# A change to a kernel

A Trainium2 kernel in raw Bass. Each change is traced through the code before it is run; then its result is given, and at the end why.

## The inputs

From the reference program:

~~~python
kernel_name = 'mk_early_fusion_d1_tok_img768_r4_f5ef48'
~~~

The reference program's inputs, by name, type and shape:

~~~text
x: float32 [16, 3, 224, 224]
txt: float32 [16, 128, 192]
L0_tok_W: float32 [192, 768]
L0_tok_b: float32 [192]
L0_tok_class_token: float32 [1, 192]
L0_tok_pos_embed: float32 [197, 192]
L0_attn_W_qkv: float32 [192, 576]
L0_attn_b_qkv: float32 [576]
L0_ffn_Wg: float32 [128, 192]
L0_ffn_e_bias: float32 [128]
L0_ffn_W_gate_up: float32 [128, 192, 928]
L0_ffn_W_down: float32 [128, 464, 192]
L0_ffn_Wsg: float32 [192, 928]
L0_ffn_Wsu: float32 [192, 928]
L0_ffn_Wsd: float32 [928, 192]
~~~

## The kernel

This version passes the check below. Parts that the changes do not touch are left out, as marked.

~~~python
import math
from contextlib import ExitStack
import concourse.bass as bass
from concourse import mybir
F32 = mybir.dt.float32
F32R = mybir.dt.float32r
BF16 = mybir.dt.bfloat16
I32 = mybir.dt.int32
WIDTH_OF = {F32: 4, F32R: 4, I32: 4, BF16: 2}
ALU = mybir.AluOpType
ACT = mybir.ActivationFunctionType
B = 16
# ... lines 13 to 18 stand in the diff
TXT = 128
IMG = NPATCH + 1
S = IMG + TXT
SP = S + 1
T = B * S
TL = [128, 128, S - 256]
E = 128
K = 6
I = 464
IS = 928
CAP = 192
CH = CAP // 2
# ... lines 31 to 56 left out
MC = D + 2
QK_COLS = 2 * 128 + MC + 1
FIRST = 2 * QK_COLS + 4 * D
# ... lines 60 to 67 left out
ROUTED = -3.3e38
def wait(eng, sem, value):
    if isinstance(value, int) and value <= 0:
        return
    eng.wait_ge(sem, value)
def wait_apart(eng, passed, *waits):
    for sem, v in waits:
        if not isinstance(v, int) or v > 0:
            eng.wait_ge(sem, v)
            eng.sem_inc(passed, 1)
def by_turns(n):
    return bass.ds((n % 2) * 3, 3)
def build(nc, xp, txt, wtok, wgu, wdn, wsg, wsu, wsd, w_first, c_base, c_late,
# ... lines 81 to 84 left out
    with ExitStack() as ctx:
        def keep(name, shape, dt=F32):
            return ctx.enter_context(nc.sbuf_tensor(name, shape, dt))
        def sem(name):
            return ctx.enter_context(nc.semaphore(name))
        psum = [ctx.enter_context(nc.psum_tensor(f"bank{i}", [128, 512], F32)) for i in range(8)]
# ... lines 91 to 111 left out
        sb = Region(start).place
        images = Region(start)
        sb = images.place
        patches = sb("patches", [128, KC, 256])
        w_tok = sb("w_tok", [128, KC, D])
        raw_s = sb("raw_s", [128, 2 * IS])
        base = sb("base", [128, 4, D])
        txt2 = sb("txt2", [128, D])
        from_addend = images.at
        addend = sb("addend", [128, 2, D])
        raw_sd = sb("raw_sd", [128, FM, D])
        raw_sl = sb("raw_sl", [3 * LAST, D])
        first = sb("first", [128, FIRST])
# ... lines 125 to 133 left out
        q_A = sb("q_A", [128, S])
# ... lines 135 to 143 left out
        h0 = sb("h0", [128, 6, D])
        h1 = sb("h1", [128, 3, D])
# ... lines 146 to 164 left out
        for i, y, hiA, loA, st in ((1, y1, y1_hiA, y1_loA, y1_B), (2, y2, y2_hiA, y2_loA, y2_B)):
            norm.append(dict(
# ... lines 167 to 169 left out
                s_stats=sem(f"stats{i}_done"), s_mv=sem(f"mv{i}_ready"), s_ve=sem(f"ve{i}_ready"),
                s_pow=sem(f"pow{i}_ready"),
                s_rstd=sem(f"rstd{i}_ready"), s_y=sem(f"y{i}_ready"), s_T=sem(f"y{i}T_in_psum"),
                s_hi=sem(f"y{i}T_hi_ready"), s_lo=sem(f"y{i}T_split"), bankA=psum[5 if i == 1 else 3],
                bankB=psum[6 if i == 1 else 4]))
        n1, n2 = norm
        from_counts = images.at
        g_hi = sb("g_hi", [128, 2, E], F32R)
# ... lines 178 to 183 stand in the diff
            return first[0:rows, at:at + cols]
        wq_T = [first_part(k * QK_COLS, 2 * 128, 96) for k in range(2)]
        wk_T = [first_part(k * QK_COLS + 256, MC, 96) for k in range(2)]
        b_row = [first_part(k * QK_COLS + 256 + MC, 1, 96) for k in range(2)]
        raw_v = first_part(2 * QK_COLS, 2 * D).rearrange("p (h c) -> p h c", h=2)
        b_v = first_part(2 * QK_COLS + 2 * D, 2 * D).rearrange("p (t c) -> p t c", t=2)
# ... lines 190 to 195 left out
        sb = chunks.place
# ... lines 197 to 206 left out
        sb = experts.place
# ... lines 208 to 215 left out
        sb = weights_split.place
# ... lines 217 to 219 left out
        sb = lists.place
# ... lines 221 to 233 left out
        before = sb("before", [CH, 2])
        tok = sb("tok", [CH, 2])
        past = sb("past", [CH, 2])
        slot_no = sb("slot_no", [CH, 2])
        slot_tok = sb("slot_tok", [CH, LIST, 2], I32)
        get_idx = [sb(f"get_idx{p}", [CH, 2], I32) for p in range(2)]
        put_idx = sb("put_idx", [CH, 2], I32)
        x_rows = [sb(f"x_rows{p}", [CH, 2, YW]) for p in range(2)]
        w_slot = [sb(f"w_slot{p}", [CH, 2]) for p in range(2)]
# ... lines 243 to 258 stand in the diff
        keep_in = sem("keep_in")
        v_hi_set = sem("v_hi_set")
        m_set = sem("m_set")
        m_hi_set = sem("m_hi_set")
        g_hi_set = sem("g_hi_set")
        qv_lo_set = sem("qv_lo_set")
        late_set = sem("late_set")
        pool_set = sem("pool_set")
        patch_in = sem("patch_in")
        patch_1_in = sem("patch_1_in")
        t1_in = sem("t1_in")
        t2_in = sem("t2_in")
        tok_mm = sem("tok_mm")
        h0_ready = sem("h0_ready")
        h0_txt = sem("h0_txt")
# ... lines 274 to 282 left out
        h1_ready = sem("h1_ready")
# ... lines 284 to 308 left out
        gu_ps = psum[0:2]
        xT_ps, dn_ps, cnt_ps = psum[2], psum[3], psum[4]
        sg_ps, su_ps, sd_ps = psum[5], psum[6], psum[7]
        def up_banks(m, alone):
            if alone == PACKED:
                bank = psum[PACKED_BANKS[m]]
                return bank[:, 0:AHEAD[0][1]], bank[:, AHEAD[0][1]:2 * AHEAD[0][1]]
            return gu_ps if alone and m % 2 else (sg_ps, su_ps)
        def down_bank(t, alone):
            if t % 2:
                return psum[2] if alone == PACKED else dn_ps if alone else su_ps
            return sd_ps
        def count_bank(n):
            return psum[1] if isinstance(n, int) and n == B - 2 else ct_ps
# ... lines 323 to 369 left out
        def load_order(eng, n):
            return eng.value_load(order[0:1, bass.ds(n, 1)], min_val=0, max_val=E - 1)
# ... lines 372 to 374 left out
        def load_pairs(eng, n_act):
            return eng.value_load(tables[0:1, bass.ds(n_act, 1)], min_val=K // 2, max_val=E // 2)
        def load_first(eng, n_act):
            return eng.value_load(tables[0:1, bass.ds(n_act + TOGETHER, 1)], min_val=K // 2, max_val=BEHIND - 1)
        def load_more(eng, n_act):
            return eng.value_load(tables[0:1, bass.ds(n_act + MORE, 1)], min_val=0, max_val=E // 2 - BEHIND + 1)
        def arrivals(j, n, p, per):
            return j * per + ((n - p) // 2 + 1) * per
        def tiles_before(o):
            if isinstance(o, int) and o <= N_AHEAD:
                return sum(t for _, _, t in AHEAD[:o])
            return AHEAD_TILES + (o - N_AHEAD) * TILES
        with nc.Block() as block:
            @block.sync
            def _(sp):
                def load_patches(n):
# ... lines 391 to 399 stand in the diff
                    rows = acc[bass.ds(n * S, S), :]
                    sp.dma_start(rows[0:256, :].rearrange("(t p) c -> p t c", p=128), h1[:, 0:2, :]).then_inc(h1_out, 16)
                    sp.dma_start(rows[256:S, :], h1[0:TL[2], 2, :]).then_inc(h1_out, 16)
                def store_rows(buf, n, cols, out_sem):
                    rows = yw[bass.ds(n * S, S), cols]
                    sp.dma_start(rows[0:256, :].rearrange("(t p) c -> p t c", p=128), buf[:, 0:2, :]).then_inc(out_sem, 16)
                    sp.dma_start(rows[256:S, :], buf[0:TL[2], 2, :]).then_inc(out_sem, 16)
                def store_weights(n):
                    wait_apart(sp, passed, (w_ready, n + 1))
                    store_rows(w_rows, n, slice(D, YW), w_out)
                def store_counts(n):
                    wait_apart(sp, passed, (ct_ready, n + 1))
                    sp.dma_start(crow[:, bass.ds(n, 1), :].rearrange("e o t -> e (o t)"), countT[:, :]).then_inc(ct_out, 16)
                def store_normed(n):
                    wait_apart(sp, passed, (n2["s_y"], n + 1))
                    store_rows(y2, n, slice(0, D), y_out)
                    wait_apart(sp, passed, (n2["s_lo"], n + 1))
                    for big, own in ((all_hiA, n2["hiA"]), (all_loA, n2["loA"]), (all_B, n2["st"])):
                        sp.dma_start(big[:, bass.ds(n * S, S)].bitcast(F32), own[:, 0:S].bitcast(F32)).then_inc(big_out, 16)
# ... lines 419 to 432 stand in the diff
                sp.dma_start(ecol[:, :], c_ecol).then_inc(keep_in, 16)
                sp.dma_start(rest_row[:, :], c_rest).then_inc(rest_in, 16)
                sp.dma_start(raw_tables, c_tables).then_inc(tables_in, 16)
                sp.wait_ge(pool_set, 2)
                for h in range(2):
                    sp.dma_start(yw[T + h * CH:T + (h + 1) * CH, :], zero[:, :]).then_inc(pad_out, 16)
                    sp.dma_start(acc[T + h * CH:T + (h + 1) * CH, :], zero[:, 0:D]).then_inc(pad_out, 16)
                load_text(2)
                columns = ((wsg, slice(0, IS), 0), (wsu, slice(IS - LAST, IS), IS), (wsu, slice(0, IS - LAST), UP))
# ... lines 442 to 449 left out
                def step(n, shared=None):
                    store_residual(n)
                    if not isinstance(n, int) or n < B - 3:
                        load(n + 3)
                    if not isinstance(n, int) or n > 0:
# ... lines 455 to 458 left out
                    if not isinstance(n, int) or n > 0:
# ... lines 460 to 480 left out
                def load_counts(j, n, first=False):
                    if not first:
# ... lines 483 to 485 left out
                def load_weights(j, n, first=False):
                    if not first:
# ... lines 488 to 493 left out
                def load_down(j, n, first=False):
                    if not first:
# ... lines 496 to 522 left out
                with sp.Fori(first_k, BEHIND) as k:
                    rows = acc[bass.ds(k * WIDTH + BASE, WIDTH), :].rearrange("(t p) n -> p t n", p=128)
# ... lines 525 to 527 left out
                    for t in range(TILES):
                        wait_apart(sp, passed, (s_rows_ready, before_k + t + 1))
                        sp.dma_start(rows[:, t, :], s_rows[:, t, :]).then_inc(stored, 16)
                wait_apart(sp, passed, *[(x, pairs * m + a) for x, m, a in (
                    (raw_in[0], 48, 48), (raw_in[1], 48, 48), (down_in[0], 16, 16), (down_in[1], 16, 16),
                    (cr_in[0], 16, 32), (cr_in[1], 16, 32))])
                wait_apart(sp, passed, (stored, 16 * TILES * BEHIND + more_k * (16 * TILES)))
            def rstd_pool(pool, c, n):
                wait_apart(pool, passed, (c["s_mv"], n + 1))
                pool.tensor_scalar(c["ve"][:, :], c["mv"][:, :, 1], EPS, None, ALU.add)
                pool.tensor_scalar(c["below"][:, :], c["mv"][:, :, 0], -1.0, None, ALU.mult).then_inc(c["s_ve"], 1)
                wait_apart(pool, passed, (c["s_ve"], n + 1), (c["s_y"], n))
                pool.tensor_tensor(c["rstd"][:, :], c["ve"][:, :], half_neg[:, :], ALU.pow).then_inc(c["s_pow"], 1)
                wait_apart(pool, passed, (c["s_pow"], n + 1))
                pool.tensor_tensor(c["shift"][:, :], c["below"][:, :], c["rstd"][:, :], ALU.mult).then_inc(c["s_rstd"], 1)
            @block.gpsimd
            def _(pool):
                pool.memset(patches_1[:, :, 0:1], 0.0)
                pool.memset(patches_1[:, :, IMG:], 0.0)
                pool.memset(patches[:, :, 0:1], 0.0)
                pool.memset(patches[:, :, IMG:], 0.0).then_inc(pool_set, 1)
# ... lines 549 to 553 left out
                pool.memset(zero, 0.0)
                pool.memset(room[:, :], ABOVE)
                pool.memset(images_full[:, :], 0.0)
                pool.memset(ones[:, :], 1.0)
                pool.memset(choice[:, :, :], LOW)
                pool.memset(w_sum[:, :], 1.0)
# ... lines 560 to 575 stand in the diff
                with pool.Fori(2, B - 2) as i:
                    step(i)
                step(B - 2)
                step(B - 1)
                def get_tokens(j, n, first=False):
                    p = n % 2
                    waits = [(idx_ready, 2 * j + n + 1)]
                    if not first:
                        waits += [(xT_mm, 2 * j + n - 1), (wslot_ready, 2 * j + n - 1)]
                    wait_apart(pool, passed, *waits)
                    pool.tensor_copy(get_idx[p][:, :], slot_tok[:, bass.ds(2 * j + n, 1), :].rearrange("p o h -> p (o h)")
                                     ).then_inc(get_idx_ready, 1)
                    wait_apart(pool, passed, (get_idx_ready, 2 * j + n + 1))
                    for h in range(2):
                        pool.indirect_dma_start(x_rows[p][:, h, :], None, yw[:, :],
                                                bass.IndirectOffsetOnAxis(ap=get_idx[p][:, h:h + 1], axis=0)).then_inc(x_in[p], 16)
                def add_rows(j, n):
                    wait_apart(pool, passed, (added, PER_PAIR * j + 32 * n + ADDED_AHEAD))
                    pool.tensor_copy(put_idx[:, :], slot_tok[:, bass.ds(2 * j + n, 1), :].rearrange("p o h -> p (o h)")
                                     ).then_inc(put_idx_ready, 1)
                    wait_apart(pool, passed, (put_idx_ready, 2 * j + n + 1), (y_ready, 2 * j + n + 2))
                    for h in range(2):
                        pool.indirect_dma_start(acc[:, :], bass.IndirectOffsetOnAxis(ap=put_idx[:, h:h + 1], axis=0),
                                                y_rows[:, h, :], None, compute_op=ALU.add).then_inc(added, 16)
                def add_shared(o, so_far, row, width, tiles):
                    wait_apart(pool, passed, (added, so_far), (s_rows_ready, tiles_before(o) + tiles))
                    r = width // tiles
                    pool.dma_start(acc[bass.ds(row, width), :].rearrange("(t p) n -> p t n", p=r), s_rows[0:r, 0:tiles, :],
                                   accum_op=ALU.add).then_inc(added, 16)
# ... lines 605 to 616 left out
                with pool.Fori(0, pairs) as j:
                    add_rows(j, 0)
                    get_tokens(j, 3)
                    get_tokens(j, 4)
                    add_rows(j, 1)
                    row = pool.value_load(tables[0:1, bass.ds(j + ADD_TO, 1)], min_val=BASE, max_val=T + CAP)
                    add_shared(j + N_AHEAD, PER_PAIR * j + 64 + ADDED_AHEAD, row, WIDTH, TILES)
# ... lines 624 to 632 stand in the diff
                    ins = act.activation(qv_hi[:, h, 0:MC], m_ps[h][:, 0:MC], ACT.Copy)
                ins.then_inc(m_hi_set, 1)
                act.wait_ge(pool_set, 2)
                def turned(n):
                    act.wait_ge(n1["s_T"], n + 1)
                    wait(act, v_mm, n)
# ... lines 639 to 643 left out
                def split_hi(n):
                    act.wait_ge(n2["s_T"], n + 1)
                    wait(act, lg_mm, n)
                    wait(act, big_out, 48 * n)
                    act.activation(n2["hiA"][:, 0:S], n2["bankA"][:, 0:S], ACT.Copy)
                    act.activation(n2["st"][0:DB, 0:S], n2["bankB"][0:DB, 0:S], ACT.Copy).then_inc(n2["s_hi"], 1)
                def normed(c, h, n):
                    act.wait_ge(c["s_rstd"], n + 1)
                    wait(act, c["s_T"], n)
                    if c is n2:
                        wait(act, y_out, 32 * n)
                    for t in range(3):
                        r = TL[t]
                        ins = act.activation(c["y"][0:r, t, 0:D], h[0:r, t, :], ACT.Identity,
                                             bias=c["shift"][0:r, t:t + 1], scale=c["rstd"][0:r, t:t + 1])
                    ins.then_inc(c["s_y"], 1)
                def q_evac(n):
                    act.wait_ge(qk_mm, 2 * n + 1)
                    act.activation(q_A[:, :], qA_ps[:, 0:S], ACT.Identity, bias=b_q[:, 0:1]).then_inc(qk_ready, 1)
# ... lines 663 to 665 left out
                def sigmoid(n):
# ... lines 667 to 669 left out
                    act.activation(sig[0:TL[2], 2, :], lg_ps[0:TL[2], 2 * E:3 * E], ACT.Sigmoid).then_inc(sig_ready, 1)
                def weights(n):
                    act.wait_ge(winv_ready, n + 1)
                    wait(act, w_out, 32 * n)
                    for t in range(3):
                        r = TL[t]
                        ins = act.activation(w_rows[0:r, t, :], w_raw[0:r, t, :], ACT.Identity, scale=w_inv[0:r, t:t + 1])
                    ins.then_inc(w_ready, 1)
# ... lines 678 to 680 left out
                    wait(act, ct_out, 16 * n)
                    now, after = turns(n)
                    act.activation(countT[:, :], count_bank(n)[:, 0:SP], ACT.Relu, bias=now, scale=-1.0)
                    wait(act, full_ready, n - 1)
                    act.activation(after, count_bank(n)[:, SP - 1:SP], ACT.Identity, bias=now, scale=-1.0).then_inc(ct_ready, 1)
                def step(n, shared=None):
# ... lines 687 to 695 stand in the diff
                        shared()
                    split_hi(n)
                    if not isinstance(n, int) or n < B - 2:
                        normed(n1, h0[:, by_turns(n + 2), :], n + 2)
                    if not isinstance(n, int) or n > 0:
                        weights(n - 1)
                    sigmoid(n)
                def shared_hi(half, i):
                    act.wait_ge(s_in, 48 + 96 * half)
                    cols = bass.ds(i * PIECE, PIECE)
                    act.activation(s_hi[:, half, cols], raw_s[:, cols], ACT.Copy).then_inc(s_hi_set, 1)
                def shared_down_hi(i):
                    act.wait_ge(s_down_in, 64)
                    rows = bass.ds(i * 2, 2)
# ... lines 710 to 713 left out
                normed(n1, h0[:, by_turns(0), :], 0)
                turned(0)
                normed(n1, h0[:, by_turns(1), :], 1)
# ... lines 717 to 778 left out
                normed(n2, h1, last - 1)
# ... lines 780 to 784 left out
                act.wait_ge(h0_ready, B)
                act.wait_ge(tok_mm, B)
                s_silu(0, width, 0, PACKED)
                s_silu(0, width, 1, PACKED)
                normed(n2, h1, last)
# ... lines 790 to 887 left out
            def _(pe):
                def split_product(ps, a, w_hi, w_lo):
                    hiA, loA, st = a
                    passes = ((hiA, w_hi[0]), (hiA, w_lo[0]), (loA, w_hi[0]), (st, w_hi[1]), (st, w_lo[1]))
                    for i, (x, w) in enumerate(passes):
                        mm = pe.matmul(ps, x, w, start=i == 0, stop=i == 4)
                    return mm
                def tokens(n, t):
                    own = patches_1 if isinstance(n, int) and n == 1 else patches
                    if t == 0:
# ... lines 898 to 904 stand in the diff
                                       w_tok[:, c, :], start=c == 0, stop=c == KC - 1)
                    if t == 1:
                        mm.then_inc(tok_mm, 1)
                def turn(c, n, counted=None):
                    pe.wait_ge(c["s_y"], n + 1)
# ... lines 910 to 914 left out
                    for t in range(3):
                        r, o = TL[t], t * 128
                        pe.transpose(c["bankA"][:, o:o + r], c["y"][0:r, t, 0:DA], ident[0:r, 0:r])
                    for t in range(3):
                        r, o = TL[t], t * 128
                        mm = pe.transpose(c["bankB"][0:DB, o:o + r], c["y"][0:r, t, DA:D], ident[0:r, 0:r])
                    mm.then_inc(c["s_T"], 1)
                def query(n):
                    pe.wait_ge(y1_A_split, n + 1)
                    wait(pe, sc_ready, 3 * n)
                    for ps, cols in ((qA_ps, slice(0, 128)), (qB_ps, slice(128, MC))):
                        passes = ((n1["hiA"], qv_hi[:, 0, cols]), (n1["hiA"], qv_lo[:, 0, cols]), (n1["loA"], qv_hi[:, 0, cols]),
                                  (n1["st"], qv_hi[:, 1, cols]), (n1["st"], qv_lo[:, 1, cols]))
                        for i, (x, w) in enumerate(passes):
                            if i == 3 and ps is qA_ps:
                                pe.wait_ge(n1["s_lo"], n + 1)
                            mm = pe.matmul(ps, w, x[:, :], start=i == 0, stop=i == 4)
                        mm.then_inc(qk_mm, 1)
                def value(n):
                    wait(pe, h1_ready, n)
                    for t in range(3):
                        r, o = TL[t], t * 128
                        data = (n1["hiA"][:, o:o + r], n1["loA"][:, o:o + r], n1["st"][:, o:o + r])
                        ps = pv_ps[0:r, t * D:(t + 1) * D] if t < 2 else pv2_ps[0:r, 0:D]
                        mm = split_product(ps, data, [qv_hi[:, h, MC:MC + D] for h in range(2)],
                                           [qv_lo[:, h, MC:MC + D] for h in range(2)])
                    mm.then_inc(v_mm, 1)
                def score(n):
                    pe.wait_ge(qk_ready, 2 * n + 2)
                    for t in range(3):
                        r, o = TL[t], t * 128
                        pe.matmul(sc_ps[t][0:r, :], yT_A[:, o:o + r], q_A[:, o:S], start=True, stop=False)
                        pe.matmul(sc_ps[t][0:r, :], yT_B[:, o:o + r], q_B[:, o:S], start=False, stop=True).then_inc(sc_mm, 1)
                def attend(n):
                    pe.wait_ge(v_ready, n + 1)
                    for t in range(3):
                        pe.wait_ge(sc_ready, 3 * n + t + 1)
                        for q in range(t, 3):
                            r = TL[q]
                            ps = pv_ps[0:r, q * D:(q + 1) * D] if q < 2 else pv2_ps[0:r, 0:D]
                            c = SOFF[t] + (q - t) * 128
                            mm = pe.matmul(ps, scores[0:TL[t], c:c + r], v_sb[0:TL[t], t, :], start=t == 0, stop=t == q)
                    mm.then_inc(pv_mm, 1)
                def logits(n):
                    pe.wait_ge(n2["s_lo"], n + 1)
                    for t in range(3):
                        r, o = TL[t], t * 128
                        data = (n2["hiA"][:, o:o + r], n2["loA"][:, o:o + r], n2["st"][:, o:o + r])
                        mm = split_product(lg_ps[0:r, t * E:(t + 1) * E], data, [g_hi[:, h, :] for h in range(2)],
                                           [g_lo[:, h, :] for h in range(2)])
                    mm.then_inc(lg_mm, 1)
                def running_counts(n):
                    pe.wait_ge(chosen_ready, n + 1)
                    for t in range(3):
                        o = t * 128
                        mm = pe.matmul(count_bank(n)[:, o:SP], chosen[0:TL[t], t, :], cum[0:TL[t], t, o:SP], start=t == 0, stop=t == 2)
                    mm.then_inc(ct_mm, 1)
                def step(n):
                    more = not isinstance(n, int) or n < B - 1
                    ahead = not isinstance(n, int) or n < B - 2
                    if more:
                        turn(n1, n + 1)
                    begun = isinstance(n, int) and n == 0
                    if ahead:
                        tokens(n + 2, 1 if begun else 0)
                    if more:
                        query(n + 1)
                        value(n + 1)
                    if ahead and not begun:
                        tokens(n + 2, 1)
                    if not isinstance(n, int) or n > 0:
# ... lines 986 to 1000 stand in the diff
                for i, cols in enumerate((slice(0, 128), slice(128, MC))):
                    for k in range(2):
                        mm = pe.matmul(bias_ps[0:cols.stop - cols.start, i:i + 1], wk_T[k][:, cols], b_row[k],
                                       start=k == 0, stop=k == 1)
                mm.then_inc(m_set, 1)
                for t in range(2):
                    tokens(1, t)
                pe.wait_ge(ident_in, 16)
                turn(n1, 0)
                tokens(2, 0)
# ... lines 1011 to 1014 left out
                attend(0)
# ... lines 1016 to 1026 left out
                def turn_rows(j, n):
                    p = n % 2
                    pe.wait_ge(x_in[p], arrivals(j, n, p, 32))
                    for h in range(2):
                        pe.transpose(xT_ps[:, h * CH:(h + 1) * CH], x_rows[p][:, h, 0:DA], ident[0:CH, 0:CH])
                        mm = pe.transpose(xT_ps[0:DB, CAP + h * CH:CAP + (h + 1) * CH], x_rows[p][:, h, DA:D],
                                          ident[0:CH, 0:CH])
                    mm.then_inc(xT_mm, 1)
                def gate_up(j, n, m):
# ... lines 1036 to 1041 left out
                    for half in range(2):
                        cols = slice(half * I + m * F, half * I + (m + 1) * F)
# ... lines 1044 to 1047 left out
                        for i, (x, w) in enumerate(passes):
                            mm = pe.matmul(ps, w, x[:, :], start=i == 0, stop=i == 4)
                    mm.then_inc(gu_mm, 1)
                def down(j, n, h):
# ... lines 1052 to 1057 left out
                    rows = slice(h * CH, (h + 1) * CH)
                    for m in range(EM):
                        mm = pe.matmul(dn_ps[0:CH, h * D:(h + 1) * D], inter[:, m, rows], down_w[n % 2][:, m, :],
                                       start=m == 0, stop=m == EM - 1)
                    if h == 1:
                        mm.then_inc(dn_mm, 1)
                def s_up(o, data, width, m, alone=False, free=None):
                    wait_apart(pe, passed, (s_inter_ready, SM * o + m - alone if free is None else free))
                    if m == 0 and not isinstance(o, int):
# ... lines 1067 to 1072 left out
                    for col, r, ps, done in products:
                        cols = slice(col, col + r)
                        passes = ((data[0], s_hi[:, 0, cols]), (data[0], s_lo[:, 0, cols]), (data[1], s_hi[:, 0, cols]),
                                  (data[2], s_hi[:, 1, cols]), (data[2], s_lo[:, 1, cols]))
                        for i, (x, w) in enumerate(passes):
                            mm = pe.matmul(ps[0:r, 0:width], w, x, start=i == 0, stop=i == 4)
                        mm.then_inc(done, 1)
                def s_down(o, width, tiles, t, alone=False, parts=range(SM), bank_free=None, loads=None):
                    r = width // tiles
                    rows = slice(t * r, (t + 1) * r)
# ... lines 1083 to 1099 left out
                    mm = pe.matmul(bank[0:r, 0:D], s_last[:, rows], s_dl[:, :], start=False, stop=loads is None)
                    if loads is not None:
                        if t == 0:
                            pe.wait_ge(added_in, loads)
                        mm = pe.matmul(bank[0:r, 0:D], ident[:, :], added_rows[:, t, :], start=False, stop=True)
                    mm.then_inc(sd_mm, 1)
                def moving(at, width):
                    return [big[:, bass.ds(at, width)] for big in (all_hiA, all_loA, all_B)]
# ... lines 1108 to 1117 left out
                pe.wait_ge(h0_ready, B)
# ... lines 1119 to 1125 left out
                turn(n2, last - 1)
                attend(last)
                logits(last - 1)
                for m in range(1, 5):
                    if m == 3:
                        pe.wait_ge(h1_ready, B)
                    s_up(0, data, width, m, PACKED, PACKED_FREE[m])
                turn(n2, last, last - 1)
# ... lines 1134 to 1152 left out
                for h in range(2):
                    mm = pe.transpose(dn_ps[0:CH, h * E:(h + 1) * E], images_full[:, h * CH:(h + 1) * CH], ident[:, :])
                mm.then_inc(full_turned, 1)
# ... lines 1156 to 1190 left out
                def together(j):
                    o = j + N_AHEAD
                    at = pe.value_load(tables[0:1, bass.ds(j + AT, 1)], min_val=BASE, max_val=T - WIDTH)
# ... lines 1194 to 1222 left out
                    down(j, 1, 1)
                with pe.Fori(0, pairs) as j:
                    together(j)
                wait_apart(pe, passed, (inter_ready, pairs * 8))
                with pe.Fori(first_k, BEHIND) as k:
                    s_alone(k + more_k + N_AHEAD, k * WIDTH + BASE, WIDTH, TILES, pairs * 2 + 1,
# ... lines 1229 to 1236 stand in the diff
                dve.wait_ge(base_set, 1)
                def stats(c, h, n):
                    for t in range(3):
                        ins = dve.bn_stats(c["stats"][0:TL[t], t, :], h[0:TL[t], t, :])
                    ins.then_inc(c["s_stats"], 1)
                    wait_apart(dve, passed, (c["s_stats"], n + 1))
                    for t in range(3):
                        ins = dve.bn_aggr(c["mv"][0:TL[t], t, :], c["stats"][0:TL[t], t, :])
                    ins.then_inc(c["s_mv"], 1)
                def split_turned(n):
                    dve.wait_ge(y1_hiA_ready, n + 1)
                    dve.tensor_tensor(n1["loA"][:, 0:S], yT_A[:, :], n1["hiA"][:, 0:S].bitcast(F32),
                                      ALU.subtract).then_inc(y1_A_split, 1)
                    dve.wait_ge(n1["s_hi"], n + 1)
                    dve.tensor_tensor(n1["st"][DB:128, 0:S], yT_B[0:DB, :], n1["st"][0:DB, 0:S].bitcast(F32),
                                      ALU.subtract).then_inc(n1["s_lo"], 1)
                def split_lo(n):
                    dve.wait_ge(n2["s_hi"], n + 1)
                    dve.tensor_tensor(n2["loA"][:, 0:S], n2["bankA"][:, 0:S], n2["hiA"][:, 0:S].bitcast(F32), ALU.subtract)
                    dve.tensor_tensor(n2["st"][DB:128, 0:S], n2["bankB"][0:DB, 0:S], n2["st"][0:DB, 0:S].bitcast(F32),
# ... lines 1257 to 1266 stand in the diff
                    wait(dve, h1_out, 32 * n)
                    wait(dve, n2["s_y"], n)
                    dve.tensor_tensor(h1[:, 0:2, :], pv_ps[:, 0:2 * D].rearrange("p (t c) -> p t c", t=2),
                                      h0[:, bass.ds((n % 2) * 3, 2), :], ALU.add)
                    dve.tensor_tensor(h1[0:TL[2], 2, :], pv2_ps[0:TL[2], 0:D],
                                      h0[0:TL[2], bass.ds((n % 2) * 3 + 2, 1), :].rearrange("p o c -> p (o c)"),
                                      ALU.add).then_inc(h1_ready, 1)
                def residual_stats(n):
                    dve.wait_ge(h1_ready, n + 1)
                    stats(n2, h1, n)
                def values(n):
                    dve.wait_ge(v_mm, n + 1)
                    dve.tensor_tensor(v_sb[:, 0:2, :], pv_ps[:, 0:2 * D].rearrange("p (t c) -> p t c", t=2), b_v, ALU.add)
                    dve.tensor_tensor(v_sb[0:TL[2], 2, :], pv2_ps[0:TL[2], 0:D], b_v[0:TL[2], 0, :],
                                      ALU.add).then_inc(v_ready, 1)
                def decay(n):
                    for t in range(3):
                        r, w = TL[t], S - t * 128
# ... lines 1285 to 1287 left out
                def choices(n):
                    dve.wait_ge(sig_ready, n + 1)
                    dve.tensor_tensor(choice[:, 0:2, 0:E], sig[:, 0:2, :], e_bias, ALU.add)
                    dve.tensor_tensor(choice[0:TL[2], 2, 0:E], sig[0:TL[2], 2, :], e_bias[0:TL[2], 0, :],
                                      ALU.add).then_inc(choice_ready, 1)
                def best_of(n):
                    wait_apart(dve, passed, (choice_ready, n + 1))
                    for t in range(3):
                        r = TL[t]
                        ins = dve.max(best[0:r, t, :], choice[0:r, t, :])
                    ins.then_inc(best_ready, 1)
# ... lines 1299 to 1301 left out
                    for t in range(3):
                        r = TL[t]
                        ins = dve.match_replace(left[0:r, t, :], best[0:r, t, :], choice[0:r, t, :], ROUTED)
                    ins.then_inc(left_ready, 1)
                def chosen_of(n):
# ... lines 1307 to 1309 left out
                    dve.tensor_tensor(chosen[0:TL[2], 2, :], left[0:TL[2], 2, 0:E], choice[0:TL[2], 2, 0:E],
# ... lines 1311 to 1315 left out
                def chosen_weights(n):
                    dve.wait_ge(chosen_ready, n + 1)
                    wait(dve, w_ready, n)
                    for t in range(3):
                        r = TL[t]
                        ins = dve.scalar_tensor_tensor(w_raw[0:r, t, :], sig[0:r, t, :], 1.0, chosen[0:r, t, :],
                                                       ALU.mult, ALU.mult, accum_out=w_sum[0:r, t:t + 1])
                        ins.then_inc(wraw_ready, 1)
                def weight_sums(n):
                    dve.wait_ge(wraw_ready, 3 * n + 3)
                    dve.tensor_scalar(w_sum2[:, :], w_sum[:, :], 1e-20, 1.0 / SCALE, ALU.add,
# ... lines 1327 to 1330 left out
                def count_full(n):
                    wait_apart(dve, passed, (ct_ready, n + 1), (full_ready, n))
                    dve.scalar_tensor_tensor(images_full[:, :], rest_all, turns(n)[1], images_full[:, :],
                                             ALU.is_le, ALU.add).then_inc(full_ready, 1)
                def step(n, shared=None):
                    ahead = not isinstance(n, int) or n < B - 2
                    more = not isinstance(n, int) or n < B - 1
                    behind = not isinstance(n, int) or n > 0
# ... lines 1339 to 1342 left out
                    if more and behind:
# ... lines 1344 to 1346 left out
                    if more:
# ... lines 1348 to 1350 left out
                    if more:
# ... lines 1352 to 1362 left out
                dve.wait_ge(v_hi_set, 1)
                dve.tensor_tensor(qv_lo[:, :, MC:MC + D], raw_v, qv_hi[:, :, MC:MC + D].bitcast(F32), ALU.subtract)
                dve.wait_ge(m_hi_set, 1)
                for h in range(2):
                    dve.tensor_tensor(qv_lo[:, h, 0:MC], m_ps[h][:, 0:MC], qv_hi[:, h, 0:MC].bitcast(F32), ALU.subtract)
                dve.tensor_copy(b_q[:, 0:1], bias_ps[:, 0:1])
# ... lines 1369 to 1374 stand in the diff
                dve.wait_ge(cum_in, 16)
                dve.tensor_copy(cum[:, :, :], cum32).then_inc(late_set, 1)
                dve.wait_ge(g_hi_set, 1)
                dve.tensor_tensor(g_lo[:, :, :], raw_g, g_hi[:, :, :].bitcast(F32), ALU.subtract).then_inc(late_set, 1)
                def shared_lo(half, i):
                    dve.wait_ge(s_hi_set, i + 1 + half * PIECES)
                    cols = bass.ds(i * PIECE, PIECE)
                    dve.tensor_tensor(s_lo[:, half, cols], raw_s[:, cols], s_hi[:, half, cols].bitcast(F32),
                                      ALU.subtract).then_inc(s_lo_set, 1)
                def shared_down_lo(i):
                    dve.wait_ge(sd_hi_set, i + 1)
                    rows = bass.ds(i * 2, 2)
# ... lines 1387 to 1408 left out
                def then(ins):
                    steps[0] += 1
                    ins.then_inc(set_dve, 1)
# ... lines 1412 to 1420 left out
                def slots(j, n, h):
                    dve.wait_ge(cnt_mm, 4 * j + 2 * n + h + 1)
                    dve.tensor_scalar(le[:, :], cnt_ps[0:CH, 1:SP], rest[:, h:h + 1], 0.0, ALU.is_ge, ALU.add,
                                      accum_out=before[:, h:h + 1]).then_inc(le_ready, 1)
                def slot_tokens(j, n):
                    e = load_order(dve, 2 * j + n)
                    wait_apart(dve, passed, (le_ready, 4 * j + 2 * n + 2))
                    dve.tensor_tensor(tok[:, :], before[:, :], tok_base[:, :, bass.ds(e, 1)].rearrange("p h o -> p (h o)"),
                                      ALU.add).then_inc(tok_ready, 1)
# ... lines 1430 to 1433 left out
                    dve.tensor_tensor(slot_tok[:, bass.ds(2 * j + n, 1), :].rearrange("p o h -> p (o h)"), tok[:, :], past[:, :],
                                      ALU.add).then_inc(idx_ready, 1)
                def slot_weights(j, n):
# ... lines 1437 to 1439 left out
                    dve.tensor_copy(w_slot[p][:, :], x_rows[p][:, :, bass.ds(e + D, 1)].rearrange("p h o -> p (h o)")).then_inc(wslot_ready, 1)
# ... lines 1441 to 1453 left out
                def weigh(j, n):
# ... lines 1455 to 1457 left out
                    for h in range(2):
                        ins = dve.tensor_scalar(y_rows[:, h, :], dn_ps[0:CH, h * D:(h + 1) * D], w_slot[n % 2][:, h:h + 1],
                                                None, ALU.mult)
                    ins.then_inc(y_ready, 1)
# ... lines 1462 to 1478 left out
                def s_sum(o, width, tiles, t, alone=False):
                    r = width // tiles
                    dve.wait_ge(s_half_ready, tiles_before(o) + t + 1)
                    dve.tensor_tensor(s_rows[0:r, t, :], down_bank(t, alone)[0:r, 0:D], s_rows[0:r, t, :],
                                      ALU.add).then_inc(s_rows_ready, 1)
# ... lines 1484 to 1539 left out
                then(dve.tensor_tensor(idle_a[:, :], rank[:, 1:2], ecol[:, :], ALU.add))
                then(dve.tensor_tensor(idle[:, :], idle_a[:, :], rank[:, 0:1], ALU.subtract))
                then(dve.tensor_tensor(diff[:, :], rank[:, 0:1], idle[:, :], ALU.subtract))
                then(dve.scalar_tensor_tensor(place[:, :], diff[:, :], active[:, 0:1], idle[:, :], ALU.mult, ALU.add))
# ... lines 1544 to 1547 left out
                dve.tensor_scalar(slot_no[:, :], rest[:, :], -1.0, ABOVE, ALU.mult, ALU.add)
# ... lines 1549 to 1656 left out
def constants():
# ... lines 1658 to 1663 left out
    for t in range(3):
        o, r = t * 128, TL[t]
# ... lines 1666 to 1682 left out
def kernel(**inputs):
# ... lines 1684 to 1688 left out
    xp = a["x"].reshape(B, 3, g, ps, g, ps).transpose(0, 1, 3, 5, 2, 4).reshape(B, KC, 128, NPATCH).transpose(0, 2, 1, 3)
# ... lines 1690 to 1693 left out
    w_first = np.zeros((128, FIRST), np.float32)
    for k in range(2):
        e = slice(k * 96, (k + 1) * 96)
        at = k * QK_COLS
        w_first[0:96, at:at + 128] = wq[0:DA, e].T
        w_first[0:96, at + 128:at + 192] = wq[DA:D, e].T
        w_first[0:96, at + 192:at + 256] = wq[DA:D, e].T
        w_first[0:96, at + 256:at + 256 + D] = wk[:, e].T
        w_first[0:96, at + 256 + D] = bk[e]
        w_first[0:96, at + 256 + MC] = bq[e]
    at = 2 * QK_COLS
    w_first[:, at:at + D] = wv[0:DA]
    w_first[0:DB, at + D:at + 2 * D] = wv[DA:D]
    w_first[DB:128, at + D:at + 2 * D] = wv[DA:D]
    w_first[:, at + 2 * D:] = np.tile(bv, 2)
    c_base = np.zeros((128, 4, D), np.float32)
    c_base[:, 0] = a["L0_tok_pos_embed"][0:128]
    c_base[0:IMG - 128, 1] = a["L0_tok_pos_embed"][128:IMG]
    c_base[0, 2] = a["L0_tok_class_token"][0]
    c_base[1:128, 2] = a["L0_tok_b"]
    c_base[0:IMG - 128, 3] = a["L0_tok_b"]
# ... lines 1715 to 1723 left out
    arrays = {
        "xp": xp,
        "txt": a["txt"],
        "wtok": a["L0_tok_W"].T.reshape(KC, 128, D).transpose(1, 0, 2),
# ... lines 1728 to 1732 left out
        "w_first": w_first,
        "c_base": c_base,
# ... lines 1735 to 1744 left out
~~~

## The check

Each version is built for the chip and then run in the instruction-level simulator with its race detector on. The run must end, and the outputs must be finite and agree with the reference within bounds. A version can fail by a data race, a semaphore race, a deadlock, NaN or inf, wrong values, a read of memory that it has not written, or a refusal by the build. The simulator fills memory that was never written with NaN and refuses most reads of bytes that still belong to an earlier tile.

## Change 1, to the kernel above

~~~diff
--- before.py
+++ after.py
@@ -13,6 +13,8 @@
 NPATCH = 196
 DIN = 768
 KC = DIN // 128
+PAIRS = KC // 2
+WARM = 10
 D = 192
 DA = 128
 DB = D - DA
@@ -178,6 +180,7 @@
         g_lo = sb("g_lo", [128, 2, E], F32R)
         cum = sb("cum", [128, 3, SP], BF16)
         patches_1 = sb("patches_1", [128, KC, 256])
+        addend_1 = sb("addend_1", [128, D])
         zero = left[0:CH, :, :].rearrange("p t n -> p (t n)")[:, 0:YW]
         raw_tables = h1[0:1, :, :].rearrange("p t n -> p (t n)")[:, 0:TABLES]
         def first_part(at, cols, rows=128):
@@ -243,16 +246,23 @@
         y_rows = sb("y_rows", [CH, 2, D])
         added_rows = Region(from_end).place("added_rows", [128, TILES, D])
         tok_ps, pv_ps, pv2_ps, lg_ps, ct_ps = psum[0], psum[1], psum[2], psum[3], psum[4]
+        tok_0_ps = (psum[0][:, 0:D], psum[5][:, 0:D])
         m_ps, bias_ps = (psum[1], psum[2]), psum[3]
         qA_ps, qB_ps = psum[7][:, 0:SP], psum[5][0:MC - 128, 0:SP]
         sc_ps = [psum[6][:, 0:S], psum[7][:, 0:S - 128], psum[7][0:TL[2], S - 128:S - 128 + TL[2]]]
         def turns(n):
             return room[:, bass.ds(n % 2, 1)], room[:, bass.ds((n + 1) % 2, 1)]
         passed = sem("passed")
-        w_in = sem("w_in")
+        w_in = [sem(f"w_in{i}") for i in range(PAIRS)]
+        patch_0_in = [sem(f"patch_0_in{i}") for i in range(PAIRS)]
+        text_in = [sem(f"text_in{i}") for i in range(2)]
+        t1_1_in = sem("t1_1_in")
         base_in = sem("base_in")
         base_set = sem("base_set")
-        first_in = sem("first_in")
+        wqk_in = sem("wqk_in")
+        wv_in = sem("wv_in")
+        bv_in = sem("bv_in")
+        warm_set = sem("warm_set")
         ident_in = sem("ident_in")
         late_in = sem("late_in")
         cum_in = sem("cum_in")
@@ -391,9 +401,9 @@
                     wait_apart(sp, passed, (tok_mm, n if not isinstance(n, int) or n > 2 else n - 1))
                     sp.dma_start(patches[:, :, 1:IMG], xp[n, :, :, :]).then_inc(patch_in, 16)
                 def load_text(n):
-                    wait_apart(sp, passed, (h0_ready, n))
+                    wait_apart(sp, passed, (h0_ready, n if not isinstance(n, int) or n > 2 else n - 1))
                     sp.dma_start(addend[IMG - 128:128, 1, :], txt[n, 0:256 - IMG, :]).then_inc(t1_in, 16)
-                    wait_apart(sp, passed, (h0_txt, n))
+                    wait_apart(sp, passed, (h0_txt, n - 2))
                     sp.dma_start(txt2[0:TL[2], :], txt[n, 256 - IMG:TXT, :]).then_inc(t2_in, 16)
                 def store_residual(n):
                     wait_apart(sp, passed, (h1_ready, n + 1))
@@ -419,14 +429,19 @@
                 def load(n):
                     load_patches(n)
                     load_text(n)
-                load(0)
-                sp.dma_start(base[:, :, :], c_base).then_inc(base_in, 16)
-                sp.dma_start(first[:, :], w_first).then_inc(first_in, 16)
+                for i in range(PAIRS):
+                    pair = slice(2 * i, 2 * i + 2)
+                    sp.dma_start(patches[:, pair, 1:IMG], xp[0, :, pair, :]).then_inc(patch_0_in[i], 16)
+                sp.dma_start(first[0:96, 0:2 * QK_COLS], w_first[0:96, 0:2 * QK_COLS]).then_inc(wqk_in, 16)
+                sp.dma_start(addend[IMG - 128:128, 1, :], txt[0, 0:256 - IMG, :]).then_inc(t1_in, 16)
+                for n in range(2):
+                    sp.dma_start(h0[0:TL[2], 3 * n + 2, :], txt[n, 256 - IMG:TXT, :]).then_inc(text_in[n], 16)
+                sp.dma_start(addend_1[IMG - 128:128, :], txt[1, 0:256 - IMG, :]).then_inc(t1_1_in, 16)
                 sp.dma_start(patches_1[:, :, 1:IMG], xp[1, :, :, :]).then_inc(patch_1_in, 16)
+                load_patches(2)
                 sp.dma_start(late[:, :], c_late).then_inc(late_in, 16)
+                sp.dma_start(first[:, FIRST - 2 * D:FIRST], w_first[:, FIRST - 2 * D:FIRST]).then_inc(bv_in, 16)
                 sp.dma_start(cum32, c_cum).then_inc(cum_in, 16)
-                load_patches(2)
-                load_text(1)
                 sp.dma_start(up_strict[:, :], c_up).then_inc(keep_in, 16)
                 sp.dma_start(rest[:, :], c_rest_col).then_inc(keep_in, 16)
                 sp.dma_start(iota[:, :], c_iota).then_inc(keep_in, 16)
@@ -560,16 +575,19 @@
                 pool.memset(w_inv[:, :], 0.0).then_inc(pool_set, 1)
                 pool.wait_ge(pool_set, 2)
                 def text_rows(n):
-                    wait_apart(pool, passed, (h1_ready, n - 1), (t2_in, 16 * n + 16))
+                    wait_apart(pool, passed, (h1_ready, n - 1), (t2_in, 16 * n - 16))
                     pool.tensor_copy(h0[0:TL[2], bass.ds((n % 2) * 3 + 2, 1), :].rearrange("p o c -> p (o c)"),
                                      txt2[0:TL[2], :]).then_inc(h0_txt, 1)
                 def step(n):
+                    begun = isinstance(n, int) and n == 0
+                    if begun:
+                        text_rows(n + 2)
                     rstd_pool(pool, n2, n)
                     if not isinstance(n, int) or n < B - 2:
-                        text_rows(n + 2)
+                        if not begun:
+                            text_rows(n + 2)
                         rstd_pool(pool, n1, n + 2)
                 for n in range(2):
-                    text_rows(n)
                     rstd_pool(pool, n1, n)
                 step(0)
                 step(1)
@@ -624,9 +642,13 @@
                 wait_apart(pool, passed, (x_in[0], pairs * 32 + 64), (x_in[1], pairs * 32 + 32))
             @block.scalar
             def _(act):
-                act.dma_start(w_tok[:, :, :], wtok).then_inc(w_in, 16)
+                for i in range(PAIRS):
+                    pair = slice(2 * i, 2 * i + 2)
+                    act.dma_start(w_tok[:, pair, :], wtok[:, pair, :]).then_inc(w_in[i], 16)
+                act.dma_start(base[:, :, :], c_base).then_inc(base_in, 16)
+                act.dma_start(first[:, 2 * QK_COLS:FIRST - 2 * D], w_first[:, 2 * QK_COLS:FIRST - 2 * D]).then_inc(wv_in, 16)
                 act.dma_start(ident[:, :], c_ident).then_inc(ident_in, 16)
-                act.wait_ge(first_in, 16)
+                act.wait_ge(wv_in, 16)
                 act.activation(qv_hi[:, :, MC:MC + D], raw_v, ACT.Copy).then_inc(v_hi_set, 1)
                 act.wait_ge(m_set, 1)
                 for h in range(2):
@@ -687,9 +709,12 @@
                     more = not isinstance(n, int) or n < B - 1
                     if more:
                         turned(n + 1)
-                    normed(n2, h1, n)
+                    if not isinstance(n, int) or n > 0:
+                        normed(n2, h1, n)
                     if more:
                         q_evac(n + 1)
+                    if isinstance(n, int) and n == 0:
+                        normed(n2, h1, n)
                     if not isinstance(n, int) or n > 0:
                         counts(n - 1)
                     if shared is not None:
@@ -898,7 +923,7 @@
                         if own is patches_1:
                             pe.wait_ge(patch_1_in, 16)
                         else:
-                            pe.wait_ge(patch_in, 16 * n if not isinstance(n, int) or n else 16)
+                            pe.wait_ge(patch_in, 16 * n - 16)
                         wait(pe, h0_ready, n)
                     for c in range(KC):
                         mm = pe.matmul(tok_ps[:, t * D:(t + 1) * D], own[:, c, t * 128:(t + 1) * 128],
@@ -986,15 +1011,25 @@
                         running_counts(n - 1)
                     if more:
                         score(n + 1)
+                    if begun:
+                        attend(n + 1)
                     turn(n2, n)
-                    if more:
+                    if more and not begun:
                         attend(n + 1)
                     logits(n)
-                pe.wait_ge(w_in, 16)
+                pe.wait_ge(warm_set, 1)
+                for i in range(WARM):
+                    pe.matmul(psum[7][:, 0:D], q_A[:, 0:128], q_A[:, 128:128 + D], start=True, stop=True)
                 pe.wait_ge(pool_set, 1)
-                for t in range(2):
-                    tokens(0, t)
-                pe.wait_ge(first_in, 16)
+                for i in range(PAIRS):
+                    pe.wait_ge(w_in[i], 16)
+                    pe.wait_ge(patch_0_in[i], 16)
+                    for t in range(2):
+                        for c in range(2 * i, 2 * i + 2):
+                            mm = pe.matmul(tok_0_ps[t], patches[:, c, t * 128:(t + 1) * 128],
+                                           w_tok[:, c, :], start=c == 0, stop=c == KC - 1)
+                mm.then_inc(tok_mm, 1)
+                pe.wait_ge(wqk_in, 16)
                 for h in range(2):
                     for k in range(2):
                         pe.matmul(m_ps[h][:, 0:MC], wq_T[k][:, h * 128:(h + 1) * 128], wk_T[k], start=k == 0, stop=k == 1)
@@ -1229,8 +1264,10 @@
                             (k + more_k) * 16 + 16)
             @block.vector
             def _(dve):
+                dve.memset(q_A[:, :], 0.0).then_inc(warm_set, 1)
                 dve.memset(yT_B[DB:DB + 1, :], 1.0)
                 dve.wait_ge(base_in, 16)
+                dve.tensor_tensor(addend_1[0:IMG - 128, :], base[0:IMG - 128, 1, :], base[0:IMG - 128, 3, :], ALU.add)
                 dve.tensor_tensor(addend[:, 0, :], base[:, 0, :], base[:, 2, :], ALU.add)
                 dve.tensor_tensor(addend[0:IMG - 128, 1, :], base[0:IMG - 128, 1, :], base[0:IMG - 128, 3, :],
                                   ALU.add).then_inc(base_set, 1)
@@ -1257,10 +1294,23 @@
                                       ALU.subtract).then_inc(n2["s_lo"], 1)
                 def token_rows(n):
                     dve.wait_ge(tok_mm, n + 1)
-                    dve.wait_ge(t1_in, 16 * n + 16)
-                    dve.tensor_tensor(h0[:, bass.ds((n % 2) * 3, 2), :], tok_ps[:, 0:2 * D].rearrange("p (t c) -> p t c", t=2),
-                                      addend[:, :, :], ALU.add).then_inc(h0_ready, 1)
-                    wait_apart(dve, passed, (h0_ready, n + 1), (h0_txt, n + 1))
+                    if isinstance(n, int) and n == 0:
+                        dve.wait_ge(t1_in, 16)
+                        for t in range(2):
+                            ins = dve.tensor_tensor(h0[:, t, :], tok_0_ps[t], addend[:, t, :], ALU.add)
+                        ins.then_inc(h0_ready, 1)
+                    elif isinstance(n, int) and n == 1:
+                        dve.wait_ge(t1_1_in, 16)
+                        dve.tensor_tensor(h0[:, 3, :], tok_ps[:, 0:D], addend[:, 0, :], ALU.add)
+                        dve.tensor_tensor(h0[:, 4, :], tok_ps[:, D:2 * D], addend_1[:, :], ALU.add).then_inc(h0_ready, 1)
+                    else:
+                        dve.wait_ge(t1_in, 16 * n)
+                        dve.tensor_tensor(h0[:, bass.ds((n % 2) * 3, 2), :],
+                                          tok_ps[:, 0:2 * D].rearrange("p (t c) -> p t c", t=2), addend[:, :, :],
+                                          ALU.add).then_inc(h0_ready, 1)
+                    if isinstance(n, int) and n < 2:
+                        dve.wait_ge(text_in[n], 16)
+                    wait_apart(dve, passed, (h0_ready, n + 1), (h0_txt, n - 1))
                     stats(n1, h0[:, by_turns(n), :], n)
                 def residual(n):
                     dve.wait_ge(pv_mm, n + 1)
@@ -1369,6 +1419,7 @@
                 dve.tensor_copy(b_q[0:MC - 128, 1:2], bias_ps[0:MC - 128, 1:2]).then_inc(qv_lo_set, 1)
                 token_rows(1)
                 split_turned(0)
+                dve.wait_ge(bv_in, 16)
                 values(0)
                 dve.wait_ge(late_in, 16)
                 decay(0)
~~~

### Trace

**Step 1. Diff in order.**
- Constants: PAIRS = 3, WARM = 10.
- SBUF: `addend_1` [128,192] F32, 768 bytes per partition.
- PSUM: `tok_0_ps` = banks 0 and 5, 192 columns each.
- Semaphores: `w_in` x3, `patch_0_in` x3, `text_in` x2, `t1_1_in`, `wqk_in`, `wv_in`, `bv_in`, `warm_set`; `first_in` goes.
- SP: `load_text` thresholds; start-up loads split and reordered; `load_text(1)` gone.
- Pool: `text_rows` only for n >= 2, moved ahead of `rstd_pool(n2, 0)` in step 0.
- ACT: `w_tok` in pairs, loads of `base` and the wv columns; in step 0 `normed(n2)` follows `q_evac(1)`.
- PE: `patch_in` threshold, warm-up into bank 7, image 0 by pairs, `attend(1)` before `turn(n2, 0)`.
- DVE: memset of `q_A`, fill of `addend_1`, three forms of `token_rows`, wait on `bv_in`.

**Step 2. Warm-up operands.** S = 197 + 128 = 325. The matmuls read `q_A[:, 0:128]` and `q_A[:, 128:320]`, inside 325 and zeroed under `warm_set`. The output is 128 x 192 F32, or 768 bytes of bank 7. ACT's first write of `q_A` waits on `qk_mm`, incremented by a later PE matmul; matmuls complete in order. Bank 7 is next written by PE itself in `query(0)` with `start=True`.

**Step 3. Image 0: do the interleaved groups damage each other?** Pair 0 runs t=0 c=0,1, then t=1 c=0,1, so both groups stay open until c=5. A start clears the written-bits over a whole bank, as the Trainium skill's PSUM page states. The groups are in `psum[0]` and `psum[5]`, so neither start reaches the other. Only c=0 starts and only c=5 stops. The last matmul raises `tok_mm` to 1 and covers both tiles.

**Step 4. Reuse of banks 0 and 5.** `tokens(1, 0)` writes bank 0 after `h0_ready` 1, and that increment sits on DVE's second addition, the one reading bank 5. `turn(n1, 0)` writes bank 5 after `s_y` 1, reached through stats and rstd after that read. The m and bias products use banks 1, 2 and 3. No conflict.

**Step 5. Patches.** Image 0 fills columns 1:197 on three semaphores; Pool writes columns 0 and 197:256 before `pool_set` 1. PE waits for these and each `w_in[i]`. `load_patches(2)` waits `tok_mm >= 1`, when image 0's matmuls are complete. `patch_in` is then 16 for image 2, 32 for image 3 and 224 for image 15, equal to `16 * n - 16`. Image 1 keeps `patches_1` and `patch_1_in`.

**Step 6. Does moving `load_patches(2)` up block SP for ever?** `tok_mm` 1 needs the zeroing, the ACT loads and the three patch loads, all issued without a wait on a later SP load. `late`, bv and cum come after it; their readers follow `token_rows(0)`. No cycle.

**Step 7. `addend` and `addend_1`.** DVE writes partitions 0..68 of `addend_1`, DMA partitions 69..127. `base_set` is on a later DVE instruction and is waited on; `t1_1_in` covers the DMA. All 128 rows are written before `token_rows(1)`. `load_text(2)` overwrites `addend[69:128, 1, :]` after `h0_ready >= 1`. Could image 1 still read it? No: it reads only `addend[:, 0, :]` and `addend_1`. `load_text(3)` waits `h0_ready >= 3`.

**Step 8. Counts for text.** `t1_in` is 16 after image 0, 32 after image 2 and 240 after image 15, matching `16 * n`. `t2_in` is 16 at image 2 and 224 at image 15, matching `16 * n - 16`. `h0_txt` reaches n-1 after `text_rows(n)`. DVE waits for n-1; the load overwriting `txt2` waits for n-2, zero for image 2 and one for image 3.

**Step 9. Direct text rows.** DMA writes `h0[0:69, 2, :]` and `h0[0:69, 5, :]`. `token_rows` writes slots 0,1 and 3,4, and waits `text_in[n]` before stats. ACT reads through `s_rstd`, which follows. Pool overwrites slot 2 only after `h1_ready` 1. Each semaphore has one producer.

**Step 10. Splitting `first`.** Columns 0:2*QK_COLS use 96 rows; every `wq_T`, `wk_T` and `b_row` view has 96. The wv part spans 2*QK_COLS to FIRST-2D, exactly `raw_v`. The tail is `b_v`, read in `values(0)` after `bv_in`. DVE's read of `raw_v` follows `v_hi_set`, which ACT raises after `wv_in`. All columns have a wait.

**Step 11. Pool order in step 0.** `text_rows(2)` needs `h1_ready` 1 and `t2_in` 16. The first comes from `residual(0)` after `attend(0)`; the second from `load_text(2)`, needing `h0_ready` 1, with `pool_set` 2 already given. Neither needs `rstd_pool(n2, 0)`.

**Step 12. `attend(1)` before `turn(n2, 0)`: a cycle?** `attend(1)` needs `v_ready` 2 and `sc_ready` up to 6. `score(1)` needs `qk_ready` 4; ACT now evacuates q before waiting on `normed(n2, h1, 0)`, and this chain needs no n2 turn. `value(1)` has waited `h1_ready` 1, so banks 1 and 2 are free for it, and DVE's `values(1)` reads them before `v_ready` 2. A cycle would need DVE to run `split_lo(0)` ahead of `decay(1)` or `values(1)`, since `split_lo(0)` needs `turn(n2, 0)`. That order is in omitted lines; no printed line shows a cycle. `turn(n2, 0)` uses banks 3 and 4, `attend(1)` banks 1 and 2.

**Step 13. Space and semaphores.** The `images` region grows by 768 bytes per partition and semaphores by 11; neither total can be formed from printed lines. New DVE operands have at most one PSUM input and start at partition 0.

**Step 14. Weighing.** No fault is found. The riskiest access is `load_text(2)` overwriting `addend` before image 1 is added; it is closed by `addend_1[:, :]` in the n == 1 branch and `h0_ready` 1. The residual doubt is DVE's hidden order in step 0 against the earlier `attend(1)`, with space second. The forecast is a pass.

Verdict before the run: it passes the check (chance of passing: 84 in 100).

### Result

The version failed with a data race.

~~~text
RaceCondition: Single-core race (core 0)
WRITE(mv1_96) without proper synchronization with prior op READ(mv1_96) which is Pool instruction #26, but this WRITE is only synchronized with Pool instructions through #24.
Prior Instruction I-1032 :  PL TensorScalarPtr out=[dt.float32@ve1_97_set:[[3, 128], [1, 3]]] in=[dt.float32@mv1_96_set+1:[[6, 128], [2, 3]], 0.00001] op0=AluOpType.add reverse0=False op1=AluOpType.bypass reverse1=False apply_transpose=False is_tensor_scalar_addr=False is_scalar_tensor_tensor=False is_tensor_tensor_scan=False negate_second_output=False 
Current Instruction I-4157 : DVE BNStatsAggregate out=[dt.float32@mv1_96_set:[[6, 128], [1, 2]]] in=[dt.float32@stats1_95_set:[[18, 128], [1, 6]]] 
~~~

## Trying a fix

The message sets a DVE bn_aggr write of `mv1_96` (I-4157) against Pool's earlier read of its variance column, offset 1 step 2, into `ve1_97` (I-1032). That read is Pool instruction #26, and the write is ordered only behind #24. In `rstd_pool(pool, n1, 0)` this is the first `tensor_scalar`. Before the change, `token_rows(1)` waited for `h0_txt` 2, raised by `text_rows(1)`, which Pool ran after that read. The change drops `text_rows(1)` and turns the threshold into `n - 1`, which is 0 at n = 1, so `wait_apart` skips it; `text_in[1]` orders only a DMA. A repair must order image 1's aggregate behind Pool's last `mv` read, which raises `s_ve`. From image 2 on, `h0_txt` still orders it. For `n2`, `residual(n)` waits `s_y`, which follows the Pool read.

~~~diff
--- before.py
+++ after.py
@@ -1311,4 +1311,5 @@
                     if isinstance(n, int) and n < 2:
                         dve.wait_ge(text_in[n], 16)
+                        wait(dve, n1["s_ve"], n)
                     wait_apart(dve, passed, (h0_ready, n + 1), (h0_txt, n - 1))
                     stats(n1, h0[:, by_turns(n), :], n)
~~~

At image 1 DVE now waits for `s_ve` 1, raised on Pool's second and last read of `mv`, so the aggregate follows both reads. Pool needs only `pool_set` 2 and `s_mv` 1, both given earlier, so no cycle arises. Later `s_ve` increments follow the counted one on Pool, and no semaphore or space is added. The remaining risk is a second fault hidden behind the first, chiefly the unprinted DVE order in step 0 against the earlier `attend(1)`. Chance of passing: 80 in 100.

The patched version failed with a data race.

~~~text
RaceCondition: Single-core race (core 0)
WRITE(below1_99) without proper synchronization with prior op READ(below1_99) which is Pool instruction #29, but this WRITE is only synchronized with Pool instructions through #28.
Prior Instruction I-1039 :  PL TensorTensor out=[dt.float32@shift1_100_set:[[3, 128], [1, 3]]] in=[dt.float32@below1_99_set:[[3, 128], [1, 3]], dt.float32@rstd1_98_set:[[3, 128], [1, 3]]] op=AluOpType.mult  update:S[rstd1_ready]++1
Current Instruction I-1043 :  PL TensorScalarPtr out=[dt.float32@below1_99_set:[[3, 128], [1, 3]]] in=[dt.float32@mv1_96_set:[[6, 128], [2, 3]], -1] op0=AluOpType.mult reverse0=False op1=AluOpType.bypass reverse1=False apply_transpose=False is_tensor_scalar_addr=False is_scalar_tensor_tensor=False is_tensor_tensor_scan=False negate_second_output=False  update:S[ve1_ready]++1
~~~

### A second try, on top of the first

The first fault is gone, and another that it hid shows: the first patch fell short of all that the dropped `h0_txt` 2 carried. The message names two Pool instructions. I-1039, Pool instruction #29, is the `shift` product of `rstd_pool(pool, n1, 0)`, reading `below1_99`. I-1043 is `rstd_pool(pool, n1, 1)` overwriting `below`, ordered only through #28, the `pow` on `s_pow`. Before the change, `text_rows(1)` came after #29, DVE waited for its `h0_txt` 2, and `s_mv` 2 brought that order back to Pool. `s_ve` 1 is raised before #29, so it does not. The repair needs `s_rstd` 1, raised by #29, which also follows both `mv` reads; DVE's wait then serves both hazards. For later images `h0_txt` carries this in `n1`, and `s_y` in `n2`.

~~~diff
--- before.py
+++ after.py
@@ -1311,5 +1311,5 @@
                     if isinstance(n, int) and n < 2:
                         dve.wait_ge(text_in[n], 16)
-                        wait(dve, n1["s_ve"], n)
+                        wait(dve, n1["s_rstd"], n)
                     wait_apart(dve, passed, (h0_ready, n + 1), (h0_txt, n - 1))
                     stats(n1, h0[:, by_turns(n), :], n)
~~~

DVE at image 1 now waits for `s_rstd` 1, so its aggregate follows both `mv` reads and the `shift` product, and `s_mv` 2 passes that order to Pool's next write of `below`. For image 0, Pool needs only `s_mv` 1 and its own counts, since `s_y` is asked for 0, so no cycle forms. Nothing is added in space. What may remain is a further ordering once carried by the dropped text copies, or step 0's unprinted DVE order. Chance of passing: 83 in 100.

The patched version passed the check.

The run confirms that a wait by DVE on `s_rstd` 1 closes both orderings; the patched version was not run on a chip. It cures the fault. It orders more than the two faults need: image 1's `bn_stats` and `bn_aggr` wait for image 0's `pow` and `shift`, though `bn_stats` touches nothing that Pool reads. The order that the change removed was stricter still, and every part of the change is kept. The printed code shows no other place to mend.

## Why change 1 failed

The rule, from the messages: a rewrite must be synchronised with the prior read, also when reader and writer are both Pool instructions. Before the change one increment protected both buffers. `text_rows(1)` was queued after `rstd_pool(pool, n1, 0)`, whose waits on `s_ve` and `s_pow` had seen the `mv` reads finish, and its count reached DVE and came back to Pool through `s_mv`.

The second rule is that a wait orders only what precedes its increment. `s_ve` comes before the last reader of `below`, while `s_rstd` sits on that reader.

A chip is exposed too: the Trainium skill's architecture page calls unsynchronised access by independent engines a real hazard. Late Pool reads of `mv` would take image 1's statistics. For `below` the case is weaker: reader and writer cover the same partitions, and by the Trainium skill's GPSIMD page each Pool core starts its next instruction only after its own share of the last. So the wait for `s_rstd` instead of `s_ve` may matter to the check alone; this is inferred. Neither was run on a chip.

The trace in hindsight. Step 8 fell short. It recorded "DVE waits for n-1" and judged the wait only by the text rows it names. It evaluated the load's threshold at images 2 and 3 but never DVE's at n = 1, where it is 0 and vanishes. It looked no further at what else hung on `h0_txt`.

Step 9 repeated this: it takes `text_in[n]` before stats as enough, which covers the data of `h0`, not the reuse of `mv` or `below`. No step listed what the removed `text_rows(1)` had ordered. The printed loop `text_rows(n)` then `rstd_pool(pool, n1, n)` shows the whole of `rstd_pool(pool, n1, 0)` ahead of image 1's `h0_txt` increment. `stats` shows a single `mv` rewritten each image with only its own `s_stats` wait before it, and `rstd_pool` rewrites a single `below` after a wait on `s_mv` alone.

The risk named in step 14, `addend` overwritten early, was indeed closed. Step 12's open question about a cycle did not come up: the patched version keeps that order and ends in the simulator. The count of 11 extra semaphores stands (13 added, 2 gone).

To carry over. When a producer step and its semaphore wait are removed, for instance because a DMA now supplies the data, list every earlier read and write on that engine's queue which the wait also covered, and look for conflicting accesses to the same buffers after it, by the waiting engine, by the producer's own or by any engine that takes its order from them. Evaluate each shifted threshold such as `n - 1` at the first trips, where it may fall to zero and disappear.
